# A change to a kernel

A Trainium2 kernel in Tile for eight cores. Each change is traced through the code before it is run; then its result is given, and at the end why.

## The reference

~~~python
import numpy as np
import jax
import jax.numpy as jnp
def _softmax(x, axis=-1):
    return jax.nn.softmax(x, axis=axis)
def _gelu(x):
    return jax.nn.gelu(x, approximate=True)
def _silu(x):
    return jax.nn.silu(x)
def _sigmoid(x):
    return jax.nn.sigmoid(x)
def _layernorm(x, axis=-1, eps=1e-05):
    m = jnp.mean(x, axis=axis, keepdims=True)
    v = jnp.var(x, axis=axis, keepdims=True)
    return (x - m) / jnp.sqrt(v + eps)
def _scatter_add(tgt, idx, src, axis=0):
    return tgt.at[idx].add(src)
def _segment_sum(src, seg, n):
    return jax.ops.segment_sum(src, seg, n)
kernel_name = 'mk_vit_tower_d1_tok_img256_r4_f80869'
def setup_float32(seed: int=0):
    np.random.seed(seed)
    _w = jnp.asarray
    def _rec_inputs():
        import jax
        import jax.numpy as jnp
        _rk = jax.random.key(0)
        x = 7.22013e-05 + 1.00017 * jax.random.normal(jax.random.fold_in(_rk, 1), (16, 1, 224, 224), jnp.float32)
        return x
    x = _rec_inputs()
    def _L0_tok_setup():
        import jax, jax.numpy as jnp
        import numpy as np
        P = 8
        C = 1
        D = 64
        key = jax.random.key(0)
        k1, k2, k3 = jax.random.split(key, 3)
        x = jax.random.normal(k1, (128, C, 64, 64), dtype=jnp.float32)
        patch_dim = P * P * C
        bound = 1.0 / np.sqrt(patch_dim)
        W = jax.random.uniform(k2, (D, patch_dim), dtype=jnp.float32, minval=-bound, maxval=bound)
        b = jax.random.uniform(k3, (D,), dtype=jnp.float32, minval=-bound, maxval=bound)
        return {'x': x, 'W': W, 'b': b}
    _L0_tok_all = _L0_tok_setup()
    _L0_tok_in = {k: v for k, v in _L0_tok_all.items() if k in ('W', 'b')}
    del _L0_tok_all
    def _L0_attn_setup():
        import jax, jax.numpy as jnp
        import numpy as np
        SEQ, BATCH, IN, HID = (512, 64, 64, 64)
        key = jax.random.key(0)
        k1, k2, k3, k4, k5 = jax.random.split(key, 5)
        s = 1.0 / np.sqrt(HID)
        return {'x_in': jax.random.normal(k1, (SEQ, BATCH, IN), dtype=jnp.float32), 'W_ih': jax.random.uniform(k2, (HID, IN), jnp.float32, -s, s), 'W_hh': jax.random.uniform(k3, (HID, HID), jnp.float32, -s, s), 'b_ih': jax.random.uniform(k4, (HID,), jnp.float32, -s, s), 'b_hh': jax.random.uniform(k5, (HID,), jnp.float32, -s, s)}
    _L0_attn_all = _L0_attn_setup()
    _L0_attn_in = {k: v for k, v in _L0_attn_all.items() if k in ('W_ih', 'W_hh', 'b_ih', 'b_hh')}
    del _L0_attn_all
    def _L0_ffn_setup():
        import jax, jax.numpy as jnp
        import numpy as np
        B, S, H, F, E, K = (8, 1024, 64, 128, 16, 2)
        EPS = 1e-05
        key = jax.random.key(0)
        ks = jax.random.split(key, 9)
        sc = 0.02
        return {'x': jax.random.normal(ks[0], (B, S, H), dtype=jnp.float32), 'gate_w': jax.random.normal(ks[1], (H, E), dtype=jnp.float32) * sc, 'gate_b': jnp.zeros((E,), dtype=jnp.float32), 'w1': jax.random.normal(ks[2], (E, H, F), dtype=jnp.float32) * sc, 'b1': jnp.zeros((E, F), dtype=jnp.float32), 'w2': jax.random.normal(ks[3], (E, F, H), dtype=jnp.float32) * sc, 'b2': jnp.zeros((E, H), dtype=jnp.float32), 'gamma': jnp.ones((H,), dtype=jnp.float32), 'beta': jnp.zeros((H,), dtype=jnp.float32)}
    _L0_ffn_all = _L0_ffn_setup()
    _L0_ffn_in = {k: v for k, v in _L0_ffn_all.items() if k in ('gate_w', 'gate_b', 'w1', 'b1', 'w2', 'b2', 'gamma', 'beta')}
    del _L0_ffn_all
    return {'x': x, 'L0_tok_W': _L0_tok_in['W'], 'L0_tok_b': _L0_tok_in['b'], 'L0_attn_W_ih': _L0_attn_in['W_ih'], 'L0_attn_W_hh': _L0_attn_in['W_hh'], 'L0_attn_b_ih': _L0_attn_in['b_ih'], 'L0_attn_b_hh': _L0_attn_in['b_hh'], 'L0_ffn_gate_w': _L0_ffn_in['gate_w'], 'L0_ffn_gate_b': _L0_ffn_in['gate_b'], 'L0_ffn_w1': _L0_ffn_in['w1'], 'L0_ffn_b1': _L0_ffn_in['b1'], 'L0_ffn_w2': _L0_ffn_in['w2'], 'L0_ffn_b2': _L0_ffn_in['b2'], 'L0_ffn_gamma': _L0_ffn_in['gamma'], 'L0_ffn_beta': _L0_ffn_in['beta']}
def reference_float32(x, L0_tok_W, L0_tok_b, L0_attn_W_ih, L0_attn_W_hh, L0_attn_b_ih, L0_attn_b_hh, L0_ffn_gate_w, L0_ffn_gate_b, L0_ffn_w1, L0_ffn_b1, L0_ffn_w2, L0_ffn_b2, L0_ffn_gamma, L0_ffn_beta):
    import jax
    import jax.numpy as jnp
    def _L0_tok_ref(x, W, b):
        import jax, jax.numpy as jnp
        import numpy as np
        P = 8
        C = 1
        D = 64
        B, c, h, w = x.shape
        p = P
        xp = x.reshape(B, c, h // p, p, w // p, p)
        xp = jnp.transpose(xp, (0, 2, 4, 3, 5, 1))
        xp = xp.reshape(B, h // p * (w // p), p * p * c)
        return jnp.einsum('bnk,dk->bnd', xp, W) + b
    def _L0_attn_ref(x_in, W_ih, W_hh, b_ih, b_hh):
        import jax, jax.numpy as jnp
        import numpy as np
        SEQ, BATCH, IN, HID = (512, 64, 64, 64)
        xp = jnp.einsum('tbi,hi->tbh', x_in, W_ih) + b_ih + b_hh
        h0 = jnp.zeros((x_in.shape[1], W_hh.shape[0]), dtype=x_in.dtype)
        def step(h, xp_t):
            h_new = jnp.tanh(xp_t + h @ W_hh.T)
            return (h_new, h_new)
        _, hiddens = jax.lax.scan(step, h0, xp)
        return hiddens
    def _L0_ffn_ref(x, gate_w, gate_b, w1, b1, w2, b2, gamma, beta):
        import jax, jax.numpy as jnp
        import numpy as np
        B, S, H, F, E, K = (8, 1024, 64, 128, 16, 2)
        EPS = 1e-05
        gate_logits = x @ gate_w + gate_b
        topk_vals, topk_idx = jax.lax.top_k(gate_logits, K)
        topk_w = jax.nn.softmax(topk_vals, axis=-1)
        h = jax.nn.relu(jnp.einsum('bsh,ehf->bsef', x, w1) + b1)
        expert_out = jnp.einsum('bsef,efh->bseh', h, w2) + b2
        sel = jnp.take_along_axis(expert_out, topk_idx[:, :, :, None], axis=2)
        moe = jnp.sum(topk_w[..., None] * sel, axis=2)
        y = x + moe
        mu = jnp.mean(y, axis=-1, keepdims=True)
        var = jnp.var(y, axis=-1, keepdims=True)
        return (y - mu) / jnp.sqrt(var + EPS) * gamma + beta
    h = _L0_tok_ref(x, L0_tok_W, L0_tok_b)
    h = h + _L0_attn_ref(_layernorm(h, axis=-1), L0_attn_W_ih, L0_attn_W_hh, L0_attn_b_ih, L0_attn_b_hh)
    h = h + _L0_ffn_ref(_layernorm(h, axis=-1), L0_ffn_gate_w, L0_ffn_gate_b, L0_ffn_w1, L0_ffn_b1, L0_ffn_w2, L0_ffn_b2, L0_ffn_gamma, L0_ffn_beta)
    return h
_drawn_inputs = setup_float32
def setup_float32(seed=0):
    import zlib
    import numpy as np
    out = dict(_drawn_inputs(seed))
    spreads = {'L0_ffn_gate_b': (0.0, 0.1),
     'L0_ffn_b1': (0.0, 0.8),
     'L0_ffn_b2': (0.0, 0.1),
     'L0_ffn_gamma': (1.0, 0.2),
     'L0_ffn_beta': (0.0, 0.1)}
    factors = {'L0_ffn_w1': 6.298, 'L0_ffn_w2': 4.721}
    for name, (base, spread) in spreads.items():
        noise = np.random.default_rng([zlib.crc32(name.encode()), seed]).standard_normal(out[name].shape)
        drawn = base * np.exp(spread * noise) if base else spread * noise
        out[name] = jnp.asarray(drawn.astype(out[name].dtype))
    for name, factor in factors.items():
        out[name] = (out[name] * factor).astype(out[name].dtype)
    return out
def setup_inputs():
    return {k: jnp.asarray(v).astype(jnp.bfloat16) for k, v in setup_float32(0).items()}
def reference(**inputs):
    out = reference_float32(**{k: v.astype(jnp.float32) for k, v in inputs.items()})
    return jax.tree.map(lambda v: v.astype(jnp.bfloat16), out)
~~~

## The kernel

This version passes the check below. Parts that the changes do not touch are left out, as marked.

~~~python
from contextlib import ExitStack
import ml_dtypes
import numpy as np
import concourse.bass as bass
from concourse import mybir
F32 = mybir.dt.float32
BF16 = mybir.dt.bfloat16
F16 = mybir.dt.float16
ACTF = mybir.ActivationFunctionType
ALU = mybir.AluOpType
PSUM = bass.MemoryType.PSUM
T, E = 16, 16
CH = [(0, 4), (4, 4), (8, 4), (12, 4)]
EPS = 1e-5
def input_shard_spec():
    return {"x": (None, None, ("core_a", "core_b"), "hbm")}
def _constants():
    q = np.zeros((64, 64), np.float64)
    for m in range(63):
        q[m, : m + 1] = 1.0
        q[m, m + 1] = -(m + 1)
        q[m] /= np.sqrt((m + 1) * (m + 2))
# ... lines 23 to 35 left out
        c[s, 5, :64] = np.eye(64)
        c[s, 5, 64:] = np.eye(64)
    return c.reshape(128, 768).astype(np.float16)
def _selectors():
    c = np.zeros((68, 17, 128), np.float16)
    for j in range(2):
        for e in range(17):
            c[17 * j + e, e, 64 * j : 64 * j + 63] = 1.0
            c[34 + 17 * j + e, e, 64 * j + 63] = 1.0
    return c.reshape(68, 17 * 128)
class Planner:
    TAIL = dict(PE=0.18, ACT=0.14, DVE=0.13, POOL=0.08, SP=0.0)
    def __init__(self):
        self.ops = []
        self.done = {}
        self.slots = dict(z=4, m=2, y0=1, y1=1)
    def ready(self, **at):
        self.done.update(at)
    def op(self, name, pri, eng, fn, after="", take=(), give=(), tail=None):
        self.ops.append((pri, len(self.ops), name, eng, fn, after.split(), take, give, tail))
    def awaited(self, e, pri, now, end):
        for o in self.todo:
            if o[0] > pri - 1.5:
                return False
            if e in o[3] and len(o[3]) == 1:
                t = max([self.done.get(a, 1e9) for a in o[5]], default=0.0)
                if now < t < end - 0.05:
                    return True
        return False
    def run(self):
        todo = sorted(self.ops, key=lambda o: o[:2])
        self.todo = todo
        free = dict.fromkeys(self.TAIL, 0.0)
        events = []
        now, order = 0.0, []
        while todo:
            for e in [e for e in events if e[0] <= now]:
                events.remove(e)
                for tag in e[1]:
                    self.slots[tag] += 1
            started, held = False, set()
            for o in todo:
                pri, _, name, eng, fn, after, take, give, tail = o
                if any(self.done.get(a, 1e9) > now for a in after):
                    continue
                if held & set(take) or any(self.slots[t] < take.count(t) for t in take):
                    held |= set(take)
                    continue
                idle = [e for e in eng if free[e] <= now and not self.awaited(e, pri, now, now + eng[e])]
                if not idle:
                    continue
                e = min(idle, key=lambda x: eng[x])
                for t in take:
                    self.slots[t] -= 1
                free[e] = now + eng[e]
                end = free[e] + (self.TAIL[e] if tail is None else tail)
                self.done[name] = end
                if give:
                    events.append((end, give))
                todo.remove(o)
                self.todo = todo
                order.append(o)
                fn(e)
                started = True
                break
            if not started:
                later = [t for t in list(free.values()) + list(self.done.values()) + [e[0] for e in events] if t > now]
                assert later, [o[2] for o in todo][:20]
                now = min(later)
def kernel(tc, ins, outs):
    with tc.manual_schedule():
        _body(tc, ins, outs)
def _body(tc, ins, outs):
    nc = tc.nc
    out = outs[0]
    PE, ACT, DVE, POOL, SP = nc.tensor, nc.scalar, nc.vector, nc.gpsimd, nc.sync
    ENG = dict(ACT=ACT, DVE=DVE, POOL=POOL)
# ... lines 113 to 117 left out
    with ExitStack() as ctx:
        pool = ctx.enter_context(tc.tile_pool(name="sb", bufs=1))
        wk = ctx.enter_context(tc.tile_pool(name="wk", bufs=2))
        ps = ctx.enter_context(tc.tile_pool(name="ps", bufs=1, space=PSUM))
        dp = ctx.enter_context(tc.tile_pool(name="dp", bufs=1, space=bass.MemoryType.DRAM))
        def sb(shape, dt, name):
            return pool.tile(shape, dt, name=name)
        def bank(name, tag, shape=(128, 512), dt=F32):
            return ps.tile(list(shape), dt, name=name, tag=tag, bufs=dict(z=4, m=2).get(tag, 1))
        def mm(o, lhsT, rhs, start, stop):
            PE.matmul(o, lhsT=lhsT, rhs=rhs, start=start, stop=stop, skip_group_check=True)
        def mm1(o, lhsT, rhs):
            PE.matmul(o, lhsT=lhsT, rhs=rhs, start=True, stop=True)
        xin = sb([112, 8, 112], BF16, "xin")
        identb = sb([128, 128], BF16, "identb")
        cstA = sb([128, 3, 128], F16, "cstA")
        cstB = sb([128, 3, 128], F16, "cstB")
        sel = sb([68, 17, 128], F16, "sel")
        W = sb([64, 2, 64], BF16, "W")
        Wih = sb([64, 64], BF16, "Wih")
        Whh = sb([64, 2, 64], BF16, "Whh")
        bcol = sb([65, 1], BF16, "bcol")
        bhc = sb([128, 1], BF16, "bhc")
        boc = sb([128, 1], BF16, "boc")
        gamb = sb([128, 1], BF16, "gamb")
        w1r = sb([65, 16, 128], BF16, "w1r")
        gwr = sb([64, 16], BF16, "gwr")
        gbr = sb([98, 16], BF16, "gbr")
        w2r = sb([128, 16, 64], BF16, "w2r")
        b2r = sb([128, 2, 64], BF16, "b2r")
        def two(name):
            return ins[name][:, :].unsqueeze(1).broadcast_to([64, 2, 64])
        def col(name):
            return ins[name][:].unsqueeze(1)
        dum = sb([1, 2], F32, "dum")
        nhalf = sb([98, 4], F32, "nhalf")
        WqB = sb([128, 128], F16, "WqB")
        WTB = sb([128, 128], BF16, "WTB")
        WhhB = sb([128, 128], BF16, "WhhB")
        WihB = sb([128, 128], F16, "WihB")
        gqB = sb([128, 32], F16, "gqB")
        GG = [sb([98, 2, 128], F16, f"GG{k}") for k in range(2)]
        c3 = cdram[:, :].rearrange("p (s c) -> p s c", s=6)
        SP.dma_start(out=xin[:], in_=ins["x"][:, 0].rearrange("t (i p) w -> (t i) p w", p=8))
        ACT.dma_start(out=cstA[:], in_=c3[:, 0:3])
        DVE.memset(dum[:, 0:1], 0.0)
        ACT.activation(out=dum[:, 1:2], in_=dum[:, 0:1], func=ACTF.Tanh)
        SP.dma_start(out=W[:], in_=two("L0_tok_W"))
        for t_ in (WqB, WihB, WhhB, WTB, gqB, b2r):
            DVE.memset(t_[:], 0.0)
        DVE.memset(bcol[64:65, :], 1.0)
        POOL.dma_start(out=bcol[0:64, :], in_=col("L0_tok_b"))
        SP.dma_start(out=Wih[:], in_=ins["L0_attn_W_ih"][:, :])
        SP.dma_start(out=Whh[:], in_=two("L0_attn_W_hh"))
        POOL.dma_start(out=bhc[0:64, :], in_=col("L0_attn_b_ih"))
        POOL.dma_start(out=bhc[64:128, :], in_=col("L0_attn_b_hh"))
        SP.dma_start(out=w1r[0:64], in_=ins["L0_ffn_w1"].rearrange("e h f -> h e f"))
        SP.dma_start(out=w1r[64:65], in_=ins["L0_ffn_b1"][:, :].unsqueeze(0))
        SP.dma_start(out=cstB[:], in_=c3[:, 3:6])
        SP.dma_start(out=w2r[:], in_=ins["L0_ffn_w2"].rearrange("e f h -> f e h"))
        SP.dma_start(out=gwr[:], in_=ins["L0_ffn_gate_w"][:, :])
        SP.dma_start(out=gbr[:], in_=ins["L0_ffn_gate_b"][:].unsqueeze(0).broadcast_to([98, 16]))
        SP.dma_start(out=sel[:], in_=sdram[:, :].rearrange("p (s c) -> p s c", s=17))
        SP.dma_start(out=b2r[34:50, 0, :], in_=ins["L0_ffn_b2"][:, :])
        SP.dma_start(out=b2r[51:67, 1, :], in_=ins["L0_ffn_b2"][:, :])
        for j in (0, 64):
            SP.dma_start(out=gamb[j : j + 64, :], in_=col("L0_ffn_gamma"))
        SP.dma_start(out=boc[0:64, :], in_=col("L0_ffn_beta"))
        SP.dma_start(out=boc[64:128, :], in_=col("L0_tok_b"))
        SP.dma_start(out=identb[:], in_=idram[:, :])
        POOL.memset(nhalf[:], -0.5)
        for k in range(2):
            POOL.memset(GG[k][:], 0.0)
            POOL.memset(GG[k][:, :, 50:51], 1.0)
            POOL.memset(GG[k][:, :, 67:68], 1.0)
        C1, IDH = cstA[:, 0, :], cstA[:, 1, :]
        V12, V3 = cstA[:, 2, 0:2], cstA[:, 2, 2:4]
        QTB, QB, DUP = cstB[:, 0, :], cstB[:, 1, :], cstB[:, 2, :]
        Wd = W[:].rearrange("d a k -> d (a k)")
        Whd = Whh[:].rearrange("d a k -> d (a k)")
        def cp(e, out, in_):
            (ACT.copy if e == "ACT" else ENG[e].tensor_copy)(out=out, in_=in_)
        EITHER = lambda n: dict(ACT=0.055 + n / 1200, DVE=0.066 + n / 960)
        S = {}
        def blk_ops(name, pri, dst, src, after, w=64, give=()):
            for j in range(2):
                op(
                    f"{name}{j}", pri, EITHER(w),
                    lambda e, j=j: cp(e, dst[64 * j : 64 * j + 64, w * j : w * j + w], src()[64 * j : 64 * j + 64]),
                    after + (f" {name}0" if j else ""), give=give if j else (),
                )
        plan.ready(
            xin=2.85, cstA=3.2, W=3.3, bcol=3.2, bhc=4.0, Wih=3.8, Whh=4.4, w1r=6.1, cstB=6.4, w2r=7.9,
            gwr=8.0, gbr=8.1, sel=9.2, b2r=9.2, gamb=10.2, boc=11.4, identb=11.9,
        )
        xp = sb([112, 7, 2, 8, 8], BF16, "xp")
        xT = sb([128, T, 7, 7], BF16, "xT")
        ihT = sb([64, 64], BF16, "ihT")
        for a in range(2):
            op(f"xp{a}", 0, dict(DVE=0.185), lambda e, a=a: DVE.tensor_copy(
                out=xp[:, :, a],
                in_=xin[:].rearrange("n p (j a q) -> n j a p q", a=2, q=8)[:, :, a],
            ), "xin")
        def wq(e):
            S["wq"] = bank("wq", "y0")
            mm1(S["wq"][:, 0:64], Wd, C1[0:64, 0:64])
        op("wq", 0, dict(PE=0.054), wq, "W cstA", ["y0"])
        blk_ops("WqB", 0, WqB, lambda: S["wq"][:, 0:64], "wq", give=["y0"])
        def transposes(h):
            j0, j1 = ((0, 4), (4, 7))[h]
            def fn(e):
                S["xt", h] = bank(f"xt{h}", "z", (128, 4, 112))
                for j in range(j0, j1):
                    mm1(
                        S["xt", h][:, j - j0, :], xp[:, j].rearrange("n a p q -> n (a p q)"),
                        IDH[0:112, 0:112],
                    )
            op(f"tr{h}", 0, dict(PE=0.094 * (j1 - j0)), fn, "xp0 xp1 cstA", ["z"])
        def xT_copy(h, t0, t1, eng, pri):
            j0, j1 = ((0, 4), (4, 7))[h]
            op(
                f"xT{h}{t0}", pri, {k: v for k, v in EITHER(7 * (t1 - t0) * (j1 - j0)).items() if k in eng},
                lambda e: cp(
                    e, xT[:, t0:t1, :, j0:j1].rearrange("k t i j -> k (t i) j"),
                    S["xt", h][:, 0 : j1 - j0, 7 * t0 : 7 * t1].rearrange("k j n -> k n j"),
                ),
                f"tr{h}" + (f" xT{h}0" if t0 else ""), give=["z"] if t0 else [],
            )
        for h in range(2):
# ... lines 247 to 249 left out
        def wi(e):
            S["wi"] = bank("wi", "y1")
            mm1(S["wi"][0:64, 0:64], Wih[:], IDH[0:64, 0:64])
            mm1(S["wi"][:, 64:128], Whd, IDH[0:64, 0:64])
        def wh(e):
            S["wh"] = bank("wh", "z")
            mm1(S["wh"][:, 0:64], C1[0:64, :], ihT[:])
        op("wi", 3, dict(PE=0.11), wi, "Wih Whh cstA", ["y1"])
        op("ihT", 3, EITHER(64), lambda e: cp(e, ihT[:], S["wi"][0:64, 0:64]), "wi")
        blk_ops("WhhB", 4, WhhB, lambda: S["wi"][:, 64:128], "wi ihT", give=["y1"])
        op("wh", 3, dict(PE=0.054), wh, "ihT", ["z"])
        blk_ops("WihB", 3, WihB, lambda: S["wh"][:, 0:64], "wh", give=["z"])
        def xTs(t0, n):
            return xT[:, t0 : t0 + n].rearrange("k t i j -> k (t i j)")
        def var_mm(sq, var_w, v_ps, n):
            for k in range(n):
                mm1(v_ps[:, 2 * k : 2 * k + 2], sq[:, 98 * k : 98 * k + 98], var_w)
        def eps_add(v_ps, n, name):
            vs = wk.tile([98, 2 * n], F32, name=f"vs{name}", tag=f"vs{n}")
            DVE.tensor_scalar(out=vs[:], in0=v_ps, scalar1=EPS, scalar2=None, op0=ALU.add)
            return vs
        def rsqrt(vs, n, name, dt):
            rs = wk.tile([98, 2 * n], dt, name=f"rs{name}", tag=f"rs{n}{dt}")
            POOL.tensor_tensor(out=rs[:], in0=vs[:], in1=nhalf[:, 0 : 2 * n], op=ALU.pow)
            return rs
        def spread(rs, b_ps, n):
            for k in range(n):
                for j in range(2):
                    mm1(
                        b_ps[64 * j : 64 * j + 64, 98 * k : 98 * k + 98],
                        rs[:, 2 * k + j : 2 * k + j + 1].broadcast_to([98, 64]), IDH[0:98, 0:98],
                    )
        u1 = [sb([128, 196], F16, f"u1_{g}") for g in range(4)]
        def bias_q(o, n):
            return (o, C1[0:65, :], bcol[:].broadcast_to([65, n]))
        def ln1(g):
            def h_mm(e):
                S["h", g] = bank(f"h{g}", "z", (128, 196))
                mm(*bias_q(S["h", g][:], 196), True, False)
                mm(S["h", g][:], WqB[:], xTs(4 * g, 4), False, True)
            def square(e):
                S["sq", g] = wk.tile([128, 196], BF16, name=f"sqa{g}", tag=f"sqa{g}", bufs=1)
                ACT.activation(out=S["sq", g][:], in_=S["h", g][:], func=ACTF.Square)
            def v1_copy(e):
                S["v1", g] = wk.tile([128, 196], F32, name=f"v1_{g}", tag=f"v1_{g}", bufs=1)
                cp(e, S["v1", g][:], S["h", g][:])
            def var(e):
                S["vb", g] = bank(f"vb{g}", "m")
                var_mm(S["sq", g], V12, S["vb", g][0:98, 0:4], 2)
            def eps(e):
                S["vs", g] = eps_add(S["vb", g][0:98, 0:4], 2, f"a{g}")
            def pw(e):
                S["rs", g] = rsqrt(S["vs", g], 2, f"a{g}", F16)
            def spr(e):
                S["sp", g] = bank(f"sp{g}", "z", (128, 196))
                spread(S["rs", g], S["sp", g], 2)
            def mul(e):
                DVE.tensor_tensor(out=u1[g][:], in0=S["v1", g][:], in1=S["sp", g][:], op=ALU.mult)
            def x_bias(e):
                S["rnn", g // 2] = bank(f"rnn{g // 2}", ("m", "y0")[g // 2], (128, 8, 49))
                mm(
                    S["rnn", g // 2][:].rearrange("k t n -> k (t n)"), DUP,
                    bhc[:].broadcast_to([128, 392]), True, False,
                )
            def x_part(e):
                dst = S["rnn", g // 2][:, 4 * (g % 2) : 4 * (g % 2) + 4].rearrange("k t n -> k (t n)")
                mm(dst, WihB[:], u1[g][:], False, False)
# ... lines 317 to 330 left out
        R = [sb([128, n, 49], F16, f"R{c}") for c, (t0, n) in enumerate(CH)]
# ... lines 332 to 334 left out
            def step(e):
                c, tl = where[t - 1]
                mm(dst(), WhhB[:], R[c][:, tl, :], False, True)
            def tanh(e):
                c, tl = where[t]
                ACT.activation(out=R[c][:, tl, :], in_=dst(), func=ACTF.Tanh)
# ... lines 341 to 356 left out
        b2h = sb([128, 128], F16, "b2h")
        gamf = sb([128, 1], F32, "gamf")
        def w1_prep(k):
            def m_(e):
                S["w1", k] = bank(f"w1p{k}", "z")
                mm1(S["w1", k][:], C1[0:65, :], w1r[:, 4 * k : 4 * k + 4, :].rearrange("h e f -> h (e f)"))
            def c_(e):
                w1d = w1q[:, 4 * k : 4 * k + 4, :].rearrange("h e f -> h (e f)")
                if e == "DVE":
                    DVE.tensor_scalar(out=w1d, in0=S["w1", k][:], scalar1=0.5, scalar2=None, op0=ALU.mult)
                else:
                    ACT.mul(out=w1d, in_=S["w1", k][:], mul=0.5)
            op(f"w1m{k}", 12 + 0.5 * k, dict(PE=0.43), m_, "w1r", ["z"])
            op(f"w1q{k}", 12 + 0.5 * k, EITHER(512), c_, f"w1m{k}", give=["z"])
        for k in range(4):
            w1_prep(k)
        def gqm(e):
            S["gq"] = bank("gqp", "z")
            mm1(S["gq"][:, 0:16], C1[0:64, :], gwr[:])
        op("gqm", 9, dict(PE=0.03), gqm, "gwr", ["z"])
        blk_ops("gqB", 9, gqB, lambda: S["gq"][:, 0:16], "gqm", 16, give=["z"])
        op("gbf", 9, dict(POOL=0.18), lambda e: POOL.tensor_copy(
            out=gbf[:], in_=gbr[:].unsqueeze(1).broadcast_to([98, 4, 16])), "gbr")
        def center(dst, src, s_, m_, a, b, name, pri, after):
            n = b - a
            op(f"{name}a", pri, dict(DVE=0.07 + n * 0.067), lambda e: DVE.reduce_sum(
                out=s_[:, a:b], in_=src[:, a:b], axis=mybir.AxisListType.X), after)
            op(f"{name}b", pri, dict(POOL=0.2), lambda e: POOL.tensor_scalar(
                out=m_[:, a:b], in0=s_[:, a:b], scalar1=1.0 / 64, scalar2=None, op0=ALU.mult), f"{name}a")
            op(f"{name}c", pri, dict(POOL=0.1 + n * 0.115), lambda e: POOL.tensor_tensor(
                out=dst[:, a:b], in0=src[:, a:b],
                in1=m_[:, a:b].unsqueeze(2).broadcast_to([128, n, 64]), op=ALU.subtract), f"{name}b")
# ... lines 389 to 391 left out
        op("b2h", 17, dict(POOL=0.49), lambda e: POOL.tensor_scalar(
            out=b2h[:], in0=b2c[:].rearrange("k a h -> k (a h)"), scalar1=0.5, scalar2=None, op0=ALU.mult),
            "b2c")
        op("gamf", 18, dict(POOL=0.12), lambda e: POOL.tensor_copy(out=gamf[:], in_=gamb[:]), "gamb")
        def wtm(e):
            S["wt"] = bank("wtp", "z")
            mm1(S["wt"][:, 0:64], Wd, IDH[0:64, 0:64])
        op("wtm", 17, dict(PE=0.054), wtm, "r7", ["z"])
        blk_ops("WTB", 17, WTB, lambda: S["wt"][:, 0:64], "wtm", give=["z"])
        v16 = [sb([128, 49 * n], F16, f"v16_{c}") for c, (t0, n) in enumerate(CH)]
        gT = [sb([128, 49 * n], F16, f"gT{c}") for c, (t0, n) in enumerate(CH)]
        gB, gdr = {}, {}
        for c, (t0, n) in enumerate(CH):
            if c:
                gB[c] = sb([128, 17, 49 * n], F16, f"gB{c}")
                gdr[c] = dp.tile([68, 49 * n], F16, name=f"gdr{c}")
        def gate(c, p):
            t0, n = CH[c]
            cw, nk = 49 * n, n // 2
            G = 2 * nk
            L = {}
# ... lines 413 to 415 left out
            def q_mm(e):
                L["q"] = bank(f"q{c}", "m")
                L["qp"], L["vp"] = L["q"][:, 0:cw], L["q"][0:98, 200 : 200 + G]
                mm(*bias_q(L["qp"], cw), True, False)
                mm(L["qp"], WqB[:], xTs(t0, n), False, False)
                mm(L["qp"], QTB, R[c][:].rearrange("k t n -> k (t n)"), False, True)
            def v_copy(e):
                cp(e, v16[c][:], L["qp"])
            def square(e):
                L["sq"] = wk.tile([128, cw], BF16, name=f"sqb{c}", tag="sqb")
                ENG[e].tensor_tensor(out=L["sq"][:], in0=v16[c][:], in1=v16[c][:], op=ALU.mult)
            def logits(e):
                for k in range(nk):
                    mm1(
                        L["q"][0:98, 256 + 32 * k : 288 + 32 * k], v16[c][:, 98 * k : 98 * k + 98],
                        gqB[:],
                    )
            def var(e):
                var_mm(L["sq"], V12, L["vp"], nk)
            def eps(e):
                L["vs"] = eps_add(L["vp"], nk, f"b{c}")
            def pw(e):
                L["rs"] = rsqrt(L["vs"], nk, f"b{c}", F32)
                L["rs4"] = L["rs"][:].rearrange("n (k a) -> n k a", k=nk)
            def rs_col(e):
                POOL.tensor_copy(out=sc[:, :, :, 16], in_=L["rs4"])
            def scale(e):
                L["lr"] = wk.tile([98, G, 16], F32, name=f"lr{c}", tag="lr")
                DVE.tensor_tensor(
                    out=L["lr"][:],
                    in0=L["q"][0:98, 256 : 256 + 16 * G].rearrange("n (g e) -> n g e", g=G),
                    in1=L["rs"][:].unsqueeze(2).broadcast_to([98, G, 16]), op=ALU.mult,
                )
            def bias(e):
                L["lg"] = wk.tile([98, G, 16], F32, name=f"lg{c}", tag="lg")
                ENG[e].tensor_tensor(out=L["lg"][:], in0=L["lr"][:], in1=gbf[:, 0:G], op=ALU.add)
            def top(e):
                L["mx"] = wk.tile([98, G, 8], F32, name=f"mx{c}", tag="mx")
                for k in range(G):
                    DVE.max(out=L["mx"][:, k, :], in_=L["lg"][:, k, :])
            def mean(e):
                L["sm"] = wk.tile([98, G], F32, name=f"sm{c}", tag="sm")
                ENG[e].tensor_tensor(
                    out=L["sm"][:], in0=L["mx"][:, :, 0], in1=L["mx"][:, :, 1], op=ALU.add
                )
            def mask(e):
                L["mk"] = wk.tile([98, G, 16], F32, name=f"mk{c}", tag="mk")
                DVE.tensor_tensor(
                    out=L["mk"][:], in0=L["lg"][:],
                    in1=L["mx"][:, :, 1:2].broadcast_to([98, G, 16]), op=ALU.is_ge,
                )
            def diff(e):
                L["dl"] = wk.tile([98, G, 16], F32, name=f"dl{c}", tag="dl")
                DVE.scalar_tensor_tensor(
                    out=L["dl"][:], in0=L["sm"][:].unsqueeze(2).broadcast_to([98, G, 16]),
                    scalar=-0.5, in1=L["lg"][:], op0=ALU.mult, op1=ALU.add,
                )
            def tanh(e):
                L["th"] = wk.tile([98, G, 16], F32, name=f"th{c}", tag="th")
                ACT.activation(out=L["th"][:], in_=L["dl"][:], func=ACTF.Tanh)
            def plain(e):
                for a in range(2):
                    DVE.scalar_tensor_tensor(
                        out=gp[:, :, a, 0:16],
                        in0=L["th"][:].rearrange("n (k a) e -> n k a e", a=2)[:, :, a, :],
                        scalar=1.0, in1=L["mk"][:].rearrange("n (k a) e -> n k a e", a=2)[:, :, a, :],
                        op0=ALU.add, op1=ALU.mult,
                    )
            def scaled(e):
                ENG[e].tensor_tensor(
                    out=sc[:, :, :, 0:16], in0=gp[:, :, :, 0:16],
                    in1=L["rs4"].unsqueeze(3).broadcast_to([98, nk, 2, 16]), op=ALU.mult,
                )
            def trans(e):
                L["t"] = bank(f"t{c}", "m", (128, cw))
                for k in range(nk):
                    mm1(L["t"][:, 98 * k : 98 * k + 98], gg[:, k, :], IDH[0:98, 0:98])
            def g_copy(e):
                cp(e, gT[c][:], L["t"][:])
            def put(e):
                SP.dma_start(out=gdr[c][:], in_=gT[c][0:68, :])
            def get(e):
                for d0, d1, r0 in ((0, 63, 0), (63, 64, 34)):
                    for j in range(2):
                        SP.dma_start(
                            out=gB[c][64 * j + d0 : 64 * j + d1].rearrange("p e n -> p (e n)"),
                            in_=gdr[c][r0 + 17 * j : r0 + 17 * j + 17, :].rearrange("e n -> (e n)")
                            .unsqueeze(0).broadcast_to([d1 - d0, 17 * cw]),
                        )
            DP = (lambda d, pl: dict(DVE=d)) if c == 0 else (lambda d, pl: dict(DVE=d, POOL=pl))
            f = n / 4
            N = lambda s: f"{s}{c}"
# ... lines 508 to 515 left out
            op(N("rc"), p + 0.1, dict(POOL=0.126), rs_col, N("p") + (f" tt{c - 2}" if c > 1 else ""))
            op(N("sc"), p, dict(DVE=0.135), scale, N("p"), give=["m"])
            op(N("bi"), p, DP(0.135, 0.275), bias, N("sc") + " gbf")
            op(N("tp"), p, dict(DVE=0.085 * G), top, N("bi"))
# ... lines 520 to 522 left out
            op(N("th"), p, dict(ACT=0.147), tanh, N("df"))
            op(N("pl"), p, dict(DVE=0.204), plain, N("th") + " " + N("mk") + (f" tt{c - 2}" if c > 1 else ""))
            op(N("sd"), p, DP(0.135, 0.25), scaled, N("pl"))
            op(N("tt"), p, dict(PE=0.17), trans, N("sd") + " " + N("rc"), ["m"])
            op(N("gT"), p, EITHER(cw), g_copy, N("tt"), give=["m"])
            if c:
                op(N("put"), p, dict(SP=0.4), put, N("gT"), tail=1.7)
                op(N("get"), p, dict(SP=1.6), get, N("put"), tail=3.4)
        def moe(c, p0, P):
            t0, n = CH[c]
            cw = 49 * n
            ge = 392 // cw
            NG = 16 // ge
            L = {}
            def xs_alloc(e):
                L["xs"] = wk.tile([128, 17, cw], F16, name=f"xs{c}", tag=f"xs{n}")
            def spread_gates(e, e0, ne):
                L["gb", e0] = bank(f"gb{c}_{e0}", "z", (128, ge, cw))
                for i in range(ne):
                    mm1(L["gb", e0][:, i], sel[:, e0 + i, :], gT[c][0:68, :])
            def xs_psum(e, e0, ne):
                b_ = L["gb", e0]
                DVE.tensor_tensor(
                    out=L["xs"][:, e0 : e0 + ne, :],
                    in0=v16[c][:].unsqueeze(1).broadcast_to([128, ne, cw]), in1=b_[:, 0:ne], op=ALU.mult,
                )
            def xs_sbuf(e, e0, ne):
                DVE.tensor_tensor(
                    out=L["xs"][:, e0 : e0 + ne, :],
                    in0=v16[c][:].unsqueeze(1).broadcast_to([128, ne, cw]),
                    in1=gB[c][:, e0 : e0 + ne, :], op=ALU.mult,
                )
            def first(e, p):
                L["z", p] = [bank(f"z{c}_{p}_{j}", "z", (128, ge, cw)) for j in range(2)]
                for el in range(ge):
                    x = ge * p + el
                    for j in range(2):
                        for f in range(2):
                            mm(
                                L["z", p][j][64 * f : 64 * f + 64, el],
                                w1q[64 * j : 64 * j + 64, x, 64 * f : 64 * f + 64],
                                L["xs"][64 * j : 64 * j + 64, x, :], True, True,
                            )
            def evac(e, p, j):
                h_ = wk.tile([128, ge * cw], BF16, name=f"h{c}_{p}_{j}", tag="h", bufs=16)
                L["h", p, j] = h_
                hd = h_[:].rearrange("f (e n) -> f e n", e=ge)
                if e == "DVE":
                    DVE.tensor_relu(out=hd, in_=L["z", p][j][:])
                else:
                    ACT.activation(out=hd, in_=L["z", p][j][:], func=ACTF.Relu)
            def second(e, p):
                if p == 0:
                    L["y"] = [bank(f"y{c}_{r}", f"y{r}", (128, cw)) for r in range(2)]
                for el in range(ge):
                    x = ge * p + el
                    for j in range(2):
                        for r in range(2):
                            mm(
                                L["y"][r][64 * j : 64 * j + 64, :],
                                w2c[64 * r : 64 * r + 64, x, :],
                                L["h", p, j][64 * r : 64 * r + 64, el * cw : (el + 1) * cw],
                                x == 0, x == 15 and r == 1,
                            )
            def rest(e):
                mm(L["y"][0][:], b2h[:], gT[c][:], False, False)
                mm(L["y"][0][:], QB, L["xs"][:, 16, :], False, True)
            N = lambda s, *a: f"{s}{c}" + "".join(f"_{x}" for x in a)
            sem = 392 / 1200
            for p in range(NG):
                ne = ge if p < NG - 1 or c == 0 else ge + 1
                pr = p0 + p * P
                if c == 0:
                    op(N("gb", p), pr - 1.0, dict(PE=sem), lambda e, p=p: spread_gates(e, ge * p, ge), N("gT") + " sel", ["z"])
                    op(N("xs", p), pr - 1.0, dict(DVE=0.477), lambda e, p=p: (xs_alloc(e) if p == 0 else None, xs_psum(e, ge * p, ge)), N("gb", p), give=["z"])
                else:
                    op(N("xs", p), pr - 1.5, dict(DVE=0.07 + 0.102 * ne * n / 4), lambda e, p=p, ne=ne: (xs_alloc(e) if p == 0 else None, xs_sbuf(e, ge * p, ne)),
                       N("get") + " " + N("v") + (f" rest{c - 2}" if c > 1 else ""))
                op(N("f", p), pr, dict(PE=sem), lambda e, p=p: first(e, p), N("xs", p) + f" w1q{(ge * p) // 4}" + (" " + N("f", p - 1) if p else ""), ["z", "z"])
                for j in range(2):
                    op(N("h", p, j), pr + 0.3, EITHER(392), lambda e, p=p, j=j: evac(e, p, j), N("f", p) + (f" s_{c - 1}_{p}" if c else ""), give=["z"])
                op(N("s_", p), pr + 1.0, dict(PE=sem), lambda e, p=p: second(e, p),
                   N("h", p, 0) + " " + N("h", p, 1) + f" w2{(ge * p) // 4}c" + (" " + N("s_", p - 1) if p else ""), ["y0", "y1"] if p == 0 else [])
            pe = p0 + NG * P
            if c == 0:
                op(N("gb", "u"), pe - 1.0, dict(PE=sem / 2), lambda e: spread_gates(e, 16, 1), N("gT") + " sel", ["z"])
                op(N("xs", "u"), pe - 1.0, dict(DVE=0.27), lambda e: xs_psum(e, 16, 1), N("gb", "u") + " " + N("xs", 0), give=["z"])
            op(N("rest"), pe + 1.0, dict(PE=0.33), rest, N("s_", NG - 1) + " b2h " + (N("xs", "u") if c == 0 else N("xs", NG - 1)))
            return L
        mine = [sb([98, n // 2, 128], BF16, f"mine{c}") for c, (t0, n) in enumerate(CH)]
        recv = [sb([7 * n, 8, 896], BF16, f"recv{c}") for c, (t0, n) in enumerate(CH)]
        def finish(c, p, M, cc):
            t0, n = CH[c]
            cw, nk = 49 * n, n // 2
            L = {}
            def res(e):
                L["b"] = bank(f"ob{c}", "m")
                L["hr"], L["vp"] = L["b"][:, 256 : 256 + cw], L["b"][0:98, 200 : 200 + 2 * nk]
                mm(L["hr"], DUP, boc[:].broadcast_to([128, cw]), True, False)
                mm(L["hr"], WTB[:], xTs(t0, n), False, False)
                mm(L["hr"], IDH, R[c][:].rearrange("k t n -> k (t n)"), False, True)
            def half(e):
                L["y1"] = wk.tile([128, cw], F32, name=f"y1_{c}", tag="y1")
                cp(e, L["y1"][:], M["y"][1][:])
            def total(e):
                L["yy"] = wk.tile([128, cw], F32, name=f"yy{c}", tag="yy")
                DVE.tensor_tensor(out=L["yy"][:], in0=L["y1"][:], in1=M["y"][0][:], op=ALU.add)
            def square(e):
                L["sq"] = wk.tile([128, cw], BF16, name=f"sqc{c}", tag="sqc")
                if e == "ACT":
                    ACT.activation(out=L["sq"][:], in_=L["yy"][:], func=ACTF.Square)
                else:
                    DVE.tensor_tensor(out=L["sq"][:], in0=L["yy"][:], in1=L["yy"][:], op=ALU.mult)
            def var(e):
                var_mm(L["sq"], V3, L["vp"], nk)
            def eps(e):
                L["vs"] = eps_add(L["vp"], nk, f"c{c}")
            def pw(e):
                L["rs"] = rsqrt(L["vs"], nk, f"c{c}", F16)
            def spr(e):
                spread(L["rs"], L["b"][:, 0:cw], nk)
            def norm(e):
                L["t1"] = wk.tile([128, cw], F32, name=f"t1{c}", tag="t1")
                DVE.scalar_tensor_tensor(
                    out=L["t1"][:], in0=L["yy"][:], scalar=gamf[:, 0:1], in1=L["b"][:, 0:cw],
                    op0=ALU.mult, op1=ALU.mult,
                )
            def add(e):
                L["o"] = wk.tile([128, cw], BF16, name=f"o{c}", tag="o")
                DVE.tensor_tensor(out=L["o"][:], in0=L["t1"][:], in1=L["hr"], op=ALU.add)
            def trans(e):
                L["op"] = bank(f"op{c}", "m", (98, nk, 128), BF16)
                for k in range(nk):
                    PE.transpose(L["op"][:, k, :], L["o"][:, 98 * k : 98 * k + 98], identb[:])
            def m_copy(e):
                cp(e, mine[c][:], L["op"][:])
            def send(e):
                L["inc"] = 0
                for k in range(nk):
                    L["inc"] += cc.remote_dma_broadcast_einops(
                        recv[c][14 * k : 14 * k + 14], mine[c][:, k, :], remote_sem=cc.sems[c],
                        repeat="R (p j) f -> S p R (j f)", sizes={"j": 7},
                    )
            def store(e):
                cc.wait_inc(cc.sems[c], L["inc"], acquire=[recv[c][:]])
                for k in range(nk):
                    for tl in range(2):
                        SP.dma_start(
                            out=out[t0 + 2 * k + tl].rearrange("(a i b j) d -> i a (b j d)", a=4, i=7, b=2),
                            in_=recv[c][14 * k + 7 * tl : 14 * k + 7 * tl + 7].rearrange("i (a b) f -> i a (b f)", a=4),
                        )
            N = lambda s: f"{s}{c}"
            f = n / 4
            last = t0 + n - 1
            near = f"s_{c}_{16 // (392 // cw) - 2}"
            op(N("res"), p - 0.5, dict(PE=0.5 * f), res, f"r{last} boc cstB WTB1 {near}", ["m"])
            op(N("hf"), p, EITHER(cw), half, N("rest"), give=["y1"])
            op(N("to"), p, dict(DVE=0.273), total, N("hf"), give=["y0"])
            op(N("sq"), p, dict(ACT=0.257, DVE=0.28), square, N("to"))
            op(N("vc"), p, dict(PE=0.1), var, N("sq") + " " + N("res"))
            op(N("ec"), p, dict(DVE=0.069), eps, N("vc"))
            op(N("pc"), p, dict(POOL=0.34 + 0.64 * f), pw, N("ec"))
            op(N("spr"), p, dict(PE=0.33 * f), spr, N("pc"))
            op(N("no"), p, dict(DVE=0.333), norm, N("spr") + " gamf")
            op(N("ad"), p, dict(DVE=0.273), add, N("no"), give=["m"])
            op(N("to_"), p, dict(PE=0.15), trans, N("ad") + " identb", ["m"])
            op(N("mc"), p, EITHER(256 * f), m_copy, N("to_"), give=["m"])
            op(N("send"), p, dict(POOL=0.2), send, N("mc"), tail=3.5)
            op(N("st"), p, dict(SP=0.57 * n), store, N("send"))
        with tc.collective(
            replica_groups=[list(range(8))], shared_outs=[r[:] for r in recv], sems=len(CH)
        ) as cc:
            P = 0.75
            tm = 16.5
            for c, (t0, n) in enumerate(CH):
                NG = 16 // (392 // (49 * n))
                gate(c, (4, 13, 18, 24)[c])
                M = moe(c, tm, P)
                tm += NG * P
                finish(c, 0 if c == len(CH) - 1 else tm + 4, M, cc)
            plan.run()
~~~

## The check

Each version is built for the chip and then run in the instruction-level simulator with its race detector on. The run must end, and the outputs must be finite and agree with the reference within bounds. A version can fail by a data race, a semaphore race, a deadlock, NaN or inf, wrong values, a read of memory that it has not written, or a refusal by the build. The simulator fills memory that was never written with NaN and refuses most reads of bytes that still belong to an earlier tile. Tile gives a tile its slot at its first write; tiles of one tag take their slots in the order in which the code first writes them, while other ready work may be reordered; a deadlock over slots is found when the kernel is built.

## Change 1, to the kernel above

~~~diff
--- before.py
+++ after.py
@@ -45,6 +45,7 @@
     return c.reshape(68, 17 * 128)
 class Planner:
     TAIL = dict(PE=0.18, ACT=0.14, DVE=0.13, POOL=0.08, SP=0.0)
+    BIAS = dict(ACT=0.0, DVE=0.25, POOL=0.3)
     def __init__(self):
         self.ops = []
         self.done = {}
@@ -74,6 +75,7 @@
                 for tag in e[1]:
                     self.slots[tag] += 1
             started, held = False, set()
+            vfree = {e: max(t, now) for e, t in free.items()}
             for o in todo:
                 pri, _, name, eng, fn, after, take, give, tail = o
                 if any(self.done.get(a, 1e9) > now for a in after):
@@ -81,10 +83,11 @@
                 if held & set(take) or any(self.slots[t] < take.count(t) for t in take):
                     held |= set(take)
                     continue
-                idle = [e for e in eng if free[e] <= now and not self.awaited(e, pri, now, now + eng[e])]
-                if not idle:
+                e = min(eng, key=lambda x: vfree[x] + eng[x] + (self.BIAS[x] if len(eng) > 1 else 0))
+                if vfree[e] > now or self.awaited(e, pri, now, now + eng[e]):
+                    vfree[e] += eng[e]
+                    held |= set(take)
                     continue
-                e = min(idle, key=lambda x: eng[x])
                 for t in take:
                     self.slots[t] -= 1
                 free[e] = now + eng[e]
@@ -138,6 +141,7 @@
         Whh = sb([64, 2, 64], BF16, "Whh")
         bcol = sb([65, 1], BF16, "bcol")
         bhc = sb([128, 1], BF16, "bhc")
+        gamr = sb([98, 64], BF16, "gamr")
         boc = sb([128, 1], BF16, "boc")
         gamb = sb([128, 1], BF16, "gamb")
         w1r = sb([65, 16, 128], BF16, "w1r")
@@ -184,6 +188,7 @@
             SP.dma_start(out=gamb[j : j + 64, :], in_=col("L0_ffn_gamma"))
         SP.dma_start(out=boc[0:64, :], in_=col("L0_ffn_beta"))
         SP.dma_start(out=boc[64:128, :], in_=col("L0_tok_b"))
+        SP.dma_start(out=gamr[:], in_=ins["L0_ffn_gamma"][:].unsqueeze(0).broadcast_to([98, 64]))
         SP.dma_start(out=identb[:], in_=idram[:, :])
         POOL.memset(nhalf[:], -0.5)
         for k in range(2):
@@ -208,7 +213,7 @@
                 )
         plan.ready(
             xin=2.85, cstA=3.2, W=3.3, bcol=3.2, bhc=4.0, Wih=3.8, Whh=4.4, w1r=6.1, cstB=6.4, w2r=7.9,
-            gwr=8.0, gbr=8.1, sel=9.2, b2r=9.2, gamb=10.2, boc=11.4, identb=11.9,
+            gwr=8.0, gbr=8.1, sel=9.2, b2r=9.2, gamb=10.2, boc=11.4, identb=12.3, gamr=11.9,
         )
         xp = sb([112, 7, 2, 8, 8], BF16, "xp")
         xT = sb([128, T, 7, 7], BF16, "xT")
@@ -582,7 +587,7 @@
                                 L["y"][r][64 * j : 64 * j + 64, :],
                                 w2c[64 * r : 64 * r + 64, x, :],
                                 L["h", p, j][64 * r : 64 * r + 64, el * cw : (el + 1) * cw],
-                                x == 0, x == 15 and r == 1,
+                                x == 0, x == 15 and (r == 1 or c == len(CH) - 1),
                             )
             def rest(e):
                 mm(L["y"][0][:], b2h[:], gT[c][:], False, False)
@@ -607,7 +612,7 @@
             if c == 0:
                 op(N("gb", "u"), pe - 1.0, dict(PE=sem / 2), lambda e: spread_gates(e, 16, 1), N("gT") + " sel", ["z"])
                 op(N("xs", "u"), pe - 1.0, dict(DVE=0.27), lambda e: xs_psum(e, 16, 1), N("gb", "u") + " " + N("xs", 0), give=["z"])
-            op(N("rest"), pe + 1.0, dict(PE=0.33), rest, N("s_", NG - 1) + " b2h " + (N("xs", "u") if c == 0 else N("xs", NG - 1)))
+            if c < len(CH) - 1: op(N("rest"), pe + 1.0, dict(PE=0.33), rest, N("s_", NG - 1) + " b2h " + (N("xs", "u") if c == 0 else N("xs", NG - 1)))
             return L
         mine = [sb([98, n // 2, 128], BF16, f"mine{c}") for c, (t0, n) in enumerate(CH)]
         recv = [sb([7 * n, 8, 896], BF16, f"recv{c}") for c, (t0, n) in enumerate(CH)]
@@ -689,8 +694,97 @@
             op(N("mc"), p, EITHER(256 * f), m_copy, N("to_"), give=["m"])
             op(N("send"), p, dict(POOL=0.2), send, N("mc"), tail=3.5)
             op(N("st"), p, dict(SP=0.57 * n), store, N("send"))
+        def finish_last(c, p, M, cc):
+            t0, n = CH[c]
+            cw, nk = 49 * n, n // 2
+            L = {}
+            def rest(e):
+                L["b"] = bank(f"ob{c}", "m")
+                L["y"] = L["b"][0:98, 0 : 128 * nk]
+                L["hr"] = L["b"][0:98, 256 : 256 + 128 * nk]
+                for k in range(nk):
+                    o, s_ = slice(128 * k, 128 * k + 128), slice(98 * k, 98 * k + 98)
+                    mm(L["hr"][:, o], boc[:].broadcast_to([128, 98]), DUP, k == 0, False)
+                    mm(L["hr"][:, o], xTs(t0, n)[:, s_], WTB[:], False, False)
+                    mm(L["hr"][:, o], R[c][:].rearrange("k t n -> k (t n)")[:, s_], IDH, False, True)
+                    mm(L["y"][:, o], M["xs"][:, 16, s_], QB, False, False)
+                    mm(L["y"][:, o], gT[c][:, s_], b2h[:], False, False)
+            def half(e, r):
+                L["yh", r] = wk.tile([128, cw], F16, name=f"yh{c}_{r}", tag=f"yh{r}", bufs=1)
+                cp(e, L["yh", r][:], M["y"][r][:])
+            def turn(e):
+                for r in (1, 0):
+                    for k in range(nk):
+                        mm(
+                            L["y"][:, 128 * k : 128 * k + 128], L["yh", r][:, 98 * k : 98 * k + 98], IDH,
+                            False, r == 0,
+                        )
+            def square(e, k):
+                L["sq", k] = wk.tile([98, 128], F32, name=f"sqd{c}_{k}", tag=f"sqd{k}", bufs=1)
+                ACT.activation(
+                    out=L["sq", k][:], in_=L["y"][:, 128 * k : 128 * k + 128], func=ACTF.Square, scale=0.125
+                )
+            def sums(e, k):
+                if k == 0:
+                    L["vs"] = wk.tile([98, 2 * nk], F32, name=f"vsd{c}", tag="vsd", bufs=1)
+                DVE.reduce_sum(
+                    out=L["vs"][:, 2 * k : 2 * k + 2], in_=L["sq", k][:].rearrange("n (j d) -> n j d", j=2),
+                    axis=mybir.AxisListType.X,
+                )
+            def pw(e):
+                ve = wk.tile([98, 2 * nk], F32, name=f"ved{c}", tag="ved", bufs=1)
+                POOL.tensor_scalar(out=ve[:], in0=L["vs"][:], scalar1=EPS, scalar2=None, op0=ALU.add)
+                L["rs"] = rsqrt(ve, nk, f"d{c}", F32)
+            def gam(e):
+                L["yg"] = wk.tile([98, nk, 2, 64], F32, name=f"yg{c}", tag="yg", bufs=1)
+                DVE.tensor_tensor(
+                    out=L["yg"][:].rearrange("n k j d -> n (k j) d"),
+                    in0=L["y"].rearrange("n (k d) -> n k d", d=64),
+                    in1=gamr[:].unsqueeze(1).broadcast_to([98, 2 * nk, 64]), op=ALU.mult,
+                )
+            def norm(e, k):
+                L["t1", k] = wk.tile([98, 2, 64], F32, name=f"t1d{c}_{k}", tag=f"t1d{k}", bufs=1)
+                DVE.tensor_tensor(
+                    out=L["t1", k][:], in0=L["yg"][:, k],
+                    in1=L["rs"][:, 2 * k : 2 * k + 2].unsqueeze(2).broadcast_to([98, 2, 64]), op=ALU.mult,
+                )
+            def add(e, k):
+                DVE.tensor_tensor(
+                    out=mine[c][:, k, :], in0=L["t1", k][:].rearrange("n j d -> n (j d)"),
+                    in1=L["hr"][:, 128 * k : 128 * k + 128], op=ALU.add,
+                )
+            def send(e, k):
+                L["inc", k] = cc.remote_dma_broadcast_einops(
+                    recv[c][14 * k : 14 * k + 14], mine[c][:, k, :], remote_sem=cc.sems[c + k],
+                    repeat="R (p j) f -> S p R (j f)", sizes={"j": 7},
+                )
+            def store(e, k):
+                cc.wait_inc(cc.sems[c + k], L["inc", k], acquire=[recv[c][14 * k : 14 * k + 14]])
+                for tl in range(2):
+                    SP.dma_start(
+                        out=out[t0 + 2 * k + tl].rearrange("(a i b j) d -> i a (b j d)", a=4, i=7, b=2),
+                        in_=recv[c][14 * k + 7 * tl : 14 * k + 7 * tl + 7].rearrange("i (a b) f -> i a (b f)", a=4),
+                    )
+            N = lambda s, k="": f"{s}{c}{k}"
+            last = t0 + n - 1
+            NG = 16 // (392 // cw)
+            near = f"s_{c}_{NG - 3}"
+            op(N("rest"), p, dict(PE=0.33 * nk), rest, f"r{last} boc cstB WTB1 b2h {near} xs{c}_{NG - 1}", ["m"])
+            op(N("ya"), p, dict(ACT=0.214), lambda e: half(e, 1), N("s_") + f"_{NG - 1}", give=["y1"])
+            op(N("yb"), p, dict(DVE=0.273), lambda e: half(e, 0), N("s_") + f"_{NG - 1}", give=["y0"])
+            op(N("tu"), p, dict(PE=0.14 * nk), turn, N("ya") + " " + N("yb") + " " + N("rest"))
+            for k in range(nk):
+                op(N("sq", k), p, dict(ACT=0.16), lambda e, k=k: square(e, k), N("tu"))
+                op(N("su", k), p, dict(DVE=0.2), lambda e, k=k: sums(e, k), N("sq", k))
+            op(N("pd"), p, dict(POOL=0.18 + 0.34 + 0.32 * nk), pw, " ".join(N("su", k) for k in range(nk)))
+            op(N("gm"), p + 0.1, dict(DVE=0.066 + 0.133 * nk), gam, N("tu") + " gamr " + N("su", nk - 1))
+            for k in range(nk):
+                op(N("no", k), p + 0.01 * k, dict(DVE=0.2), lambda e, k=k: norm(e, k), N("gm") + " " + N("pd"))
+                op(N("ad", k), p + 0.02, dict(DVE=0.2), lambda e, k=k: add(e, k), N("no", k))
+                op(N("send", k), p, dict(POOL=0.2), lambda e, k=k: send(e, k), N("ad", k), tail=3.0)
+                op(N("st", k), p, dict(SP=1.2), lambda e, k=k: store(e, k), N("send", k))
         with tc.collective(
-            replica_groups=[list(range(8))], shared_outs=[r[:] for r in recv], sems=len(CH)
+            replica_groups=[list(range(8))], shared_outs=[r[:] for r in recv], sems=len(CH) + CH[-1][1] // 2 - 1
         ) as cc:
             P = 0.75
             tm = 16.5
@@ -699,5 +793,5 @@
                 gate(c, (4, 13, 18, 24)[c])
                 M = moe(c, tm, P)
                 tm += NG * P
-                finish(c, 0 if c == len(CH) - 1 else tm + 4, M, cc)
+                (finish_last(c, 0, M, cc) if c == len(CH) - 1 else finish(c, tm + 4, M, cc))
             plan.run()
~~~

### Trace

1. The hunks in order.
 - `Planner.BIAS` and `vfree` change engine choice and issue order. A blocked op now adds to `vfree` and to `held`.
 - `gamr` [98,64] BF16 is added, loaded on SP; `plan.ready` gains `gamr=11.9` and moves `identb` to 12.3.
 - `second`: the stop flag now covers r=0 for c=3. The `rest` op is dropped from `moe` for c=3.
 - `finish_last`: new tiles `yh`, `sqd`, `vsd`, `ved`, `yg`, `t1d`, one "m" bank `ob3`, reads of `xs`, `gT`, `R`, `xT`, and sends on `cc.sems[3]` and `cc.sems[4]`.
 - `sems=len(CH) + CH[-1][1] // 2 - 1`; the dispatch calls `finish_last` for c=3.

2. Can the planner stop on its assert or hit a missing key? `BIAS` lacks PE and SP, but it is read only when `len(eng) > 1`, and the printed multi-engine dictionaries hold ACT, DVE and POOL only. For a stall, take the first ready op that finds its slots. It starts, or `free[e] > now`, or `awaited` found a finish time `t > now`; both of the latter appear in `later`. A later op delayed by a raised `vfree` or by `held` therefore sits behind one with a future time. No empty `later` arises from the new branch.

3. Can the new order make a pool slot circular? `rest` of c=3 takes "m" and nothing gives it back.
 - Two "m" slots exist. `res2` takes one and `ad2` gives it, before `to_2` takes one and `mc2` gives it. Each earlier chunk holds one at a time, so one remaining slot suffices. `rest3` waits for `s_3_5`, so gate 3 has finished with its own "m" banks.
 - `y0`, `y1`: `s_3_0` takes both; `ya` gives y1 and `yb` gives y0, each after its reader.
 - "h" has 16 buffers and chunk c writes 8 x 2. `h{c}_{p}` still waits for `s_{c-1}_{p}`.
 - `xs4` has 2 buffers; the xs ops of c=3 name `rest1`, which still exists. Nothing printed names `rest3` outside `finish_last`.
 - `rs2` F32 is shared with `gate`: the order rsb2, rsb3, rsd3 reuses slots whose readers (`scale`, `scaled`, `rs_col`) precede every gate-3 result.
 No chain holds a slot while needing another that waits on it.

4. Does the new engine choice place an illegal operand? The allowed sets are unchanged. The printed `DP` ops that may land on POOL (`bias`, `scaled`) have `lr`, `gbf`, `gp` and `rs` in SBUF. In `finish_last`, POOL touches only `vs`, `ve`, `nhalf` and the send. PSUM readers are ACT (`half` r=1, `square`) and DVE (`half` r=0, `gam`, `add`), each with one PSUM input.

5. Bank `ob3`: with n=4, nk=2. `y` is columns 0:256, `hr` is 256:512, so 512 fp32 = 2048 bytes, exactly one bank. Does one `start` serve four column groups? The first matmul is `hr` k=0 with start True. The Trainium skill's PSUM page says such a matmul clears the bits of the whole bank on the quadrants written; 98 partitions touch all four.
 - k=0: boc/DUP writes 256:384, then xT/WTB and R/IDH add. xs/QB lands on 0:128 with clear bits and overwrites; gT/b2h adds.
 - k=1: start False on 384:512, bits clear, overwrites, then adds; likewise 128:256.
 - `turn`: r=1 then r=0 add to 0:128 and 128:256, start False, bits set.
 All groups have the same 98 partitions and disjoint columns, and no second start occurs.

6. Are the transposed products right? The old forms were DUP.T@boc, WTB.T@xT, IDH.T@R, b2h.T@gT and QB.T@xs16. The new ones exchange lhsT and rhs, giving the transposes. Shapes: lhsT [128,98], rhs [128,128], out [98,128]. `boc` broadcast as lhsT has stride zero, a form `spread` also gives the PE. `IDH` is used whole in `res` as identity. `M["xs"]` is the moe dictionary entry, and slot 16 is written by `xs3_7` with ne=3 (14, 15, 16); `rest` names `xs3_7`. The residual and the moe sum both arrive as rows of tokens with columns (j,d).

7. Does removing `rest` from moe lose or misplace a term? y0 now stops at x=15 and holds only expert sums; the b2 and QB terms sit in `ob3`. `yh` 1 and 0 come from the two banks after `s_3_7`, written by `ya` and `yb` before `tu` reads them. Every term is added once. F16 rounding of `yh` is about 2^-11, below that of the BF16 output.

8. Variance: scale 0.125 squares to 1/64, and 64 columns per j are summed, a mean square; EPS follows. The old path used `V3`, whose fill in `_constants` is left out. No mean is subtracted there either, so the old `yy` was taken as centred, and `center` on weights agrees. Scale: gates are (th+1)·mask, twice the softmax, against `w1q` x 0.5 and `b2h` x 0.5, so y has natural scale and 1/64 is the required weight. That closes against the reference rather than against the unseen constant.

9. Order of reads and writes. `su30` allocates `vs`, and both sums must precede `pd`, which names both. `sq30` sorts before `sq31`, and both use ACT only, so `su30` is ready first and leads on DVE. `gm` waits for `tu`, `gamr` and `su31`, hence after both ACT reads of `ob3`; Tile also serializes a same-bank pair from two engines. `no` waits for `gm` and `pd`; `add` for its k. `gamr` [98,64] is wholly written by one DMA before `gam`.
 Shapes: `yg` viewed [98,4,64]; `y` as 256/64=4 groups; `gamr` [98,4,64]; `rs[:, 2k:2k+2]` to [98,2,64]. Columns 2k+j match those of `vs`.

10. Semaphores: sems = 4 + 2 - 1 = 5. k=0 uses sems[3], k=1 sems[4]; chunks 0 to 2 use 0 to 2. Can a wait meet the wrong increments? Each has one send and one wait, with its own `L["inc", k]`. The halves are recv[3][0:14] and [14:28], and `mine` columns are distinct, so send 1 cannot touch bytes that store 0 reads. The wait acquires the same slice that the send fills. `send3k` precedes `st3k` in issue order, identically on all cores, so SP waits on no later send of its own program.

11. Names: "sq30", "no31", "send30" and the like meet no printed name; "s_3_7" and "s_3_5" match moe's spelling. The new tiles take about 4 KiB per partition, small. `identb` is still used by chunks 0 to 2, and its ready time is only an estimate.

12. Weighing: no certain fault was found. The riskiest access is `turn` adding into columns of `ob3` that never had their own start. It is closed by `k == 0` on the bank's first matmul, together with `tu` naming `rest`. Residual doubt lies in the reordered planner with untracked two-buffer tags and in the split acquire. The forecast is a pass.

Verdict before the run: it passes the check (chance of passing: 82 in 100).

### Result

The version passed the check.

## Why change 1 passed

A near version gave wrong values:

~~~text
AssertionError: relative error 2.076968e-01 > 2e-2
assert 0.2076968337474106 < 0.02
~~~

From that version to this one:

~~~diff
--- before.py
+++ after.py
@@ -588,5 +588,5 @@
                                 w2c[64 * r : 64 * r + 64, x, :],
                                 L["h", p, j][64 * r : 64 * r + 64, el * cw : (el + 1) * cw],
-                                x == 0, x == 15 and r == 1,
+                                x == 0, x == 15 and (r == 1 or c == len(CH) - 1),
                             )
             def rest(e):
@@ -705,8 +705,8 @@
                 for k in range(nk):
                     o, s_ = slice(128 * k, 128 * k + 128), slice(98 * k, 98 * k + 98)
-                    mm(L["hr"][:, o], boc[:].broadcast_to([128, 98]), DUP, True, False)
+                    mm(L["hr"][:, o], boc[:].broadcast_to([128, 98]), DUP, k == 0, False)
                     mm(L["hr"][:, o], xTs(t0, n)[:, s_], WTB[:], False, False)
                     mm(L["hr"][:, o], R[c][:].rearrange("k t n -> k (t n)")[:, s_], IDH, False, True)
-                    mm(L["y"][:, o], M["xs"][:, 16, s_], QB, True, False)
+                    mm(L["y"][:, o], M["xs"][:, 16, s_], QB, False, False)
                     mm(L["y"][:, o], gT[c][:, s_], b2h[:], False, False)
             def half(e, r):
~~~

The riskiest place is bank `ob3`, where four column groups share 2048 bytes on the same 98 partitions while the two `y` groups stay open until `turn`. The rule comes from the Trainium skill's PSUM page: a matmul with `first_mm` clears the written bits, not the data, of the whole bank on the quadrants it writes, and a later matmul without it overwrites where the bit is clear.

In this version only `boc[:].broadcast_to([128, 98]), DUP, k == 0, False` starts, once, as the bank's first matmul. Every later group finds its own bits clear, overwrites once, then adds. Nothing clears a bit before `turn` adds `yh` to columns 0:128 and 128:256.

The near version started four times: `DUP, True, False` and `QB, True, False` for each k. At k=1 both starts cleared the bits of columns 0:128, which already held the `QB` and `b2h` terms of k=0. The r=1 matmul of `turn` then overwrote them, so those terms were lost in the 98 rows of k=0 of chunk 3, two tokens to a row. Columns 128:256, started last, kept theirs, and both `hr` groups were complete before a later start. Finite numbers missing a term fit the message's relative error 2.076968e-01, though it names no tensor. The other hunk changes only a `stop` flag, on the expert sums in bank `y0` and not on `ob3`, where the terms were lost; the same page says that setting `last_mm` has no observable effect on hardware. So that hunk does not account for the lost terms. No chip run is shown.

The trace in hindsight. The forecast was right. Step 5 decided it: one start for the bank, and `turn` adding where the bits are set. Recounted, the columns 0:256 and 256:512 make 512 fp32, 2048 bytes, and the semaphores 4 + 2 - 1 = 5.

Step 4 is false in "POOL touches only `vs`, `ve`, `nhalf` and the send": `rsqrt` on POOL also writes `rs`, which lies in SBUF.

Step 4's list of `DP` operations and step 8's centring and `QB` scale rest partly on left-out lines. Step 12's doubts about the reordered planner and the split acquire are settled for this simulator run; no chip run shows them.

To carry over. When several accumulation groups are packed into one PSUM bank on the same partitions and some stay open, follow every `start` to see whether it clears the bits of a group that a later matmul must still add to.
